# A change to a kernel

A Trainium2 kernel in raw Bass. Each change is traced through the code before it is run; then its result is given, and at the end why.

## The inputs

From the reference program:

~~~python
kernel_name = 'mk_recurrent_d2_jaxref_r8_bb9a08'
~~~

The reference program's inputs, by name, type and shape:

~~~text
L0_attn_x: float32 [2, 1024, 512]
L0_attn_w_gate: float32 [1376, 512]
L0_attn_w_up: float32 [1376, 512]
L0_attn_w_down: float32 [512, 1376]
L0_ffn_weight: float32 [512, 512]
L0_ffn_bias: float32 [512]
L1_attn_Win: float32 [64, 512]
L1_attn_bin: float32 [64]
L1_attn_ln1_w: float32 [4, 64]
L1_attn_ln1_b: float32 [4, 64]
L1_attn_phz_re: float32 [4, 64]
L1_attn_phz_im: float32 [4, 64]
L1_attn_lc_re: float32 [4, 64]
L1_attn_lc_im: float32 [4, 64]
L1_attn_sc_lin: float32 [4, 64]
L1_attn_ln2_w: float32 [4, 64]
L1_attn_ln2_b: float32 [4, 64]
L1_attn_W1: float32 [4, 256, 64]
L1_attn_b1: float32 [4, 256]
L1_attn_W2: float32 [4, 64, 256]
L1_attn_b2: float32 [4, 64]
L1_attn_lnl_w: float32 [64]
L1_attn_lnl_b: float32 [64]
L1_attn_Wout: float32 [512, 64]
L1_attn_bout: float32 [512]
L1_ffn_W: float32 [512, 512]
L1_ffn_bias: float32 [512]
L1_ffn_A: float32 [16, 16, 512]
L1_ffn_Bf: float32 [16, 512, 16]
L1_ffn_coeffs: float32 [16]
L1_ffn_scales: float32 [16]
~~~

## The kernel

This version passes the check below. Parts that the changes do not touch are left out, as marked.

~~~python
from contextlib import ExitStack
import concourse.bass as bass
from concourse import mybir
F32 = mybir.dt.float32
F32R = mybir.dt.float32r
I32 = mybir.dt.int32
I8 = mybir.dt.int8
ALU = mybir.AluOpType
ACT = mybir.ActivationFunctionType
AX_X = mybir.AxisListType.X
P = 128
EPS = 1e-5
TOKENS, HID, INNER = 2048, 512, 1376
KH = HID // P
TILES = TOKENS // P
# ... lines 16 to 35 left out
BATCH, SEQ, DIM, DFF, DEPTH, VOCAB = 2, 1024, 64, 256, 4, 512
NB = 512
HALVES = SEQ // NB
PER_HALF = TILES // HALVES
# ... lines 40 to 43 left out
(C_L1W, C_L1B, C_PR, C_PI, C_LR, C_LI, C_SCL, C_L2W, C_L2B, C_B2) = range(10)
NPAR = 10
# ... lines 46 to 53 left out
N_PAR = 2 * BATCH + 2
# ... lines 55 to 58 left out
def mixture_kernel(nc, x, wg_t, wu_t, wd_t, tern_w, ffn_bias, win_t, cols, last_cols, b1_cols,
# ... lines 60 to 66 left out
    with ExitStack() as ctx:
# ... lines 68 to 72 left out
        ps_a = psum("ps_a", [P, 3, NB])
# ... lines 74 to 102 left out
        par = over_weights(DEPTH * NPAR)
# ... lines 104 to 125 left out
        win = over_weights(KH, DIM)
# ... lines 127 to 158 left out
        def norm2_eps(dve, t0, t1):
# ... lines 160 to 165 left out
            dve.tensor_scalar(v, v, EPS, None, ALU.add).then_inc(eps2, 1)
# ... lines 167 to 175 left out
        def norm2_apply(act, n, m):
            t = 4 * ORDER[m // 4] + m % 4
            act.wait_ge(nmr_s, n)
            act.activation(xn_tile(m), x1_row(t), ACT.Identity,
                           scale=rs2[:, t:t + 1], bias=nmr[:, t:t + 1]).then_inc(xn_s, 1)
        def tables_start(pool):
            pool.wait_ge(par_in, 16 * N_PAR)
            pv = par.rearrange("p (l j) -> p l j", j=NPAR)
# ... lines 184 to 196 left out
            run(tt(t0, t0, t1, ALU.add))
# ... lines 198 to 202 left out
            run(tt(e_re, e_re, t1, ALU.add))
            run(tt(t0, lr, e_re, ALU.mult), tt(t1, li, e_im, ALU.mult),
                tt(t2, lr, e_im, ALU.mult), tt(t3, li, e_re, ALU.mult))
            run(tt(u0[:, 0, :], t0, t1, ALU.subtract), tt(t2, t2, t3, ALU.add))
            run(pool.tensor_scalar(u0[:, 1, :], t2, -1.0, None, ALU.mult))
            assert n[0] == N_START
        def tables_powers(pool, half, first, last):
# ... lines 210 to 222 left out
            for w in (2 ** j for j in range(first, last)):
# ... lines 224 to 229 left out
                run(tt(z[:, 0, :, w:2 * w], q[0], q[1], ALU.subtract),
                    tt(z[:, 1, :, w:2 * w], q[2], q[3], ALU.add),
                    tt(e_re, t0, t1, ALU.subtract), tt(e_im, t2, t2, ALU.add), tt(t3, t0, t1, ALU.add))
                run(pool.tensor_scalar(t3, t3, -1.0, 2.0, ALU.mult, ALU.add))
# ... lines 234 to 288 left out
        with ExitStack() as bctx:
# ... lines 290 to 298 left out
            w2 = sb("w2", [P, DEPTH * 2, DIM])
            b1_c = sb("b1_c", [P, DEPTH * 2])
# ... lines 301 to 304 left out
            w1 = sb("w1", [P, DEPTH, DFF])
# ... lines 306 to 396 left out
        last_in = sem("last_in")
# ... lines 398 to 418 left out
        bc_ps = sem("bc_ps")
        bc_s = sem("bc_s")
        ln_cent = by_half("ln_cent")
        ln_xc = by_half("ln_xc")
# ... lines 423 to 427 left out
        ln_bc = by_half("ln_bc")
        ln_y = by_half("ln_y")
        ln_o = by_half("ln_o")
# ... lines 431 to 447 left out
        bank2 = [ps_a[:, 2, :], ps_b[:, 0, :]]
        bankg = [ps_b[:, 1, :], ps_b[:, 2, :]]
        bankx = [ps_t[:, 0, :], ps_t[:, 1, :]]
        FF = 2 * 4
        N_LAST = 1 + BATCH + BATCH
        HALF_TILES = TILES // BATCH // HALVES
        ORDERED = [8 * b + HALF_TILES * c + j for c in range(HALVES) for j in range(HALF_TILES)
                   for b in range(BATCH)]
# ... lines 456 to 462 left out
        STEP_ENDS = [sum(sum(fill) for fill in FILLS[:phase + 1]) for phase in range(len(FILLS))]
        def gates_ended(phase, *spots):
            tiles = []
            for spot in spots:
                done = STEP_ENDS[phase] - sum(FILLS[phase][spot:])
                tiles += [k for k in range(TILES) if done < (k + 1) * (PRODUCTS + 1) <= done + FILLS[phase][spot]]
            return tiles
        def gates_begun(phase):
            return [k for k in range(TILES)
                    if STEP_ENDS[phase - 1] <= k * (PRODUCTS + 1) < STEP_ENDS[phase]]
        def cs(c):
            return slice(c * NB, (c + 1) * NB)
        def pcol(l, j):
            return par[:, NPAR * l + j:NPAR * l + j + 1]
        def mixing(phase):
            return phase // 2, phase % 2
        def feeding(phase):
            return (phase - 1) // 2, (phase - 1) % 2
        def decays(c):
            return bank2[c][:, 0:1]
        def up_bank(c, u):
            return (bankx + [bank1[1 - c], bank2[c]])[u]
        def output_bank(m):
            banks = [bank2[0], bankg[1], bankx[0], bankx[1], bank1[0], bank2[0], bankx[0], bankx[1],
                     bank1[0], bank2[0], bank1[1], bankx[0], bankx[1], bankg[0], bankg[1], bank2[1]]
            return banks[m]
        TOKEN_BANK = (0, 1, 2, 3, 4, 5, 0, 1, 4, 5, 0, 6, 4, 5, 0, 6)
        def token_bank(i):
            return ([bank2[1]] + bankg + [bank2[0]] + bankx + [bank1[1]])[TOKEN_BANK[i]]
        def takes_on_vector(i):
            return i in (1, 3) if i < PER_HALF else i < PER_HALF + 4
# ... lines 494 to 500 left out
        def tables(engine, passed, l, first, last):
# ... lines 502 to 509 left out
            steps = ((t, ci, fi, ALU.mult), (co, cr, fr, ALU.mult), (co, co, t, ALU.subtract),
                     (t, ci, fr, ALU.mult), (si, cr, fi, ALU.mult), (si, si, t, ALU.add))
# ... lines 512 to 518 left out
        def _(sp):
# ... lines 520 to 544 left out
            def second_layer():
                sp.wait_ge(gate_done, TILES)
                for b in range(BATCH):
                    for dst, src in ((par, cols), (par_last, last_cols)):
                        sp.dma_start(dst[b * DIM:(b + 1) * DIM, :], src).then_inc(par_in, 16)
# ... lines 550 to 582 left out
            sp.dma_start(b1_c[:], b1_cols).then_inc(last_in, 16)
            sp.wait_ge(row_out, 16)
            sp.wait_ge(rows_zero, 1)
            for n in range(2):
                for r in range(0, P if n else DIM, 32):
# ... lines 588 to 590 left out
            for b in range(BATCH):
                sp.dma_start(w1[b * DIM:(b + 1) * DIM, :, :], w1_t.rearrange("l p n -> p l n")
                             ).then_inc(last_in, 16)
            for b in range(BATCH):
                sp.dma_start(wout[b * DIM:(b + 1) * DIM, :], wout_t).then_inc(last_in, 16)
# ... lines 596 to 601 left out
        def _(pool):
# ... lines 603 to 620 left out
            def residual(p, t, resident=False):
# ... lines 622 to 625 left out
                pool.tensor_tensor(row, xres[:, t, 0:HID], gate2[:, t, :], ALU.add).then_inc(x1_ready, 1)
# ... lines 627 to 664 left out
            for b in range(BATCH):
                half = slice(b * DIM, (b + 1) * DIM)
                make(pool.memset(center[half, half], -1.0 / DIM))
                make(pool.memset(means[half, b:b + 1], 1.0 / DIM))
            make(pool.tensor_tensor(center, center, ident[:], ALU.add))
# ... lines 670 to 674 left out
            for k in range(ER // P):
                pool.tensor_scalar(f_b[:, k, :], f_b[:, k, :], f_w[:, 0, k:k + 1], 0.0,
                                   ALU.mult, ALU.add).then_inc(fold_b, 1)
# ... lines 678 to 692 left out
            def turn_real(l, c):
                pool.wait_ge(cv_wi[c], l + 1)
                settled(pool, pool_passed)
                pool.tensor_tensor(w_re[:, cs(c)], y[:, cs(c)], rot[:, l, 0, :], ALU.mult).then_inc(cv_wr[c], 1)
            def back_imaginary(l, c):
                pool.wait_ge(cv_ui[c], l + 1)
                pool.tensor_tensor(w_im[:, cs(c)], u_im[:, cs(c)], rot[:, l, 1, :], ALU.mult).then_inc(cv_b[c], 1)
            def last_sum(m):
                if on_pool(m):
                    t = ORDERED[m]
                    pool.wait_ge(o_used, m + 1)
                    pool.tensor_tensor(x1_row(t), g2[:, slot(t), :], x1_row(t), ALU.add).then_inc(o_pool, 1)
# ... lines 705 to 716 left out
            for phase in range(1, PHASES - 2):
                l, c = mixing(phase)
                k, d = feeding(phase)
# ... lines 720 to 724 left out
                tables_some(6 + 3 * phase, 9 + 3 * phase)
# ... lines 726 to 734 left out
        def _(act):
# ... lines 736 to 785 left out
            def search(p, n):
# ... lines 787 to 791 left out
                if n == 0:
                    act.activation(c, below[:, 1:2], ACT.Identity, bias=c,
# ... lines 794 to 797 left out
                if n == STEPS - 1:
                    act.activation(cand_up[:], width_a[:, STEPS:STEPS + 1], ACT.Identity,
# ... lines 800 to 803 left out
                act.activation(cand[:, 1:2], side[:], ACT.Identity, bias=c,
# ... lines 805 to 877 left out
            for m in range(PER_HALF):
# ... lines 879 to 884 left out
            def squares(q, c):
# ... lines 886 to 889 left out
                act.activation(sq[:, cs(c)], bank1[c] if q % 2 else h[:, cs(c)], ACT.Square).then_inc(ln_sq[c], 1)
            def centered(q, c):
                act.activation(h[:, cs(c)], bank1[c], ACT.Copy).then_inc(ln_xc[c], 1)
            def norm_out(q, c, func, w, b):
                act.wait_ge(ln_y[c], q + 1)
                act.activation(y[:, cs(c)], xc[:, cs(c)], func, scale=w, bias=b).then_inc(ln_o[c], 1)
# ... lines 896 to 901 left out
                act.wait_ge(down_done, LAST_DOWN)
                act.wait_ge(xt_v if takes_on_vector(i) else xt_a, taken(i))
                act.activation(xs_hi[:, k % SPLIT, :, :], xt[:, i, :].rearrange("p (k n) -> p k n", k=KH),
                               ACT.Copy).then_inc(xs_h, 1)
            def hidden(l, c, u):
                act.wait_ge(f_full, FF * l + 4 * c + u + 1)
                act.activation(hs[c][:, u, :], up_bank(c, u), ACT.Silu,
                               bias=b1_c[:, 2 * l + u // 2:2 * l + u // 2 + 1]).then_inc(f_free, 1)
            def weights_high(k):
                act.wait_ge(free, k + 1)
                act.activation(weff_hi[:, k, :], f_wt[:, k, :], ACT.Copy).then_inc(weff_h, 1)
            zt_high(PAIRS, 2)
            zt_high(PAIRS, 3)
            act.wait_ge(full, KH)
            for m in range(PER_HALF, PER_HALF + 2):
                norm2_apply(act, 1, m)
            zt_high(PAIRS, 4)
            for m in range(PER_HALF + 2, LOADED):
                norm2_apply(act, 1, m)
            for k in range(2):
                weights_high(k)
            zt_high(PAIRS, 5)
            take_tile(0)
            take_tile(2)
            for k in range(2, KH):
                weights_high(k)
            act.wait_ge(tb, N_RAD)
            act.activation(rho[:], rad, ACT.Tanh).then_inc(rho_s, 1)
            act.wait_ge(mk, N_MK)
            act.activation(ones_r[:], ones, ACT.Copy).then_inc(rows_r, 1)
            for i in range(4, PER_HALF):
                take_tile(i)
            for k in range(2):
                gate_hi(k)
            act.wait_ge(rows_in, 16 * 6)
            act.activation(row_r[:], row_f[:], ACT.Copy).then_inc(rows_r, 1)
            squares(0, 0)
            for k in range(2, 4):
                gate_hi(k)
            for m in range(LOADED, TILES):
                norm2_apply(act, 2, m)
            act.wait_ge(par_in, 16 * N_PAR)
            norm_out(0, 0, ACT.Silu, pcol(0, C_L1W), pcol(0, C_L1B))
            for i in range(LOADED, TILES):
                take_tile(i)
            gate(0)
            for phase in range(1, PHASES - 2):
                l, c = mixing(phase)
                k, d = feeding(phase)
                q, n = 2 * l, 2 * k + 1
                squares(q, c)
                squares(n, d)
                centered(n, d)
                for t in gates_ended(phase - 1, 5) + gates_ended(phase, 0, 1):
                    if t:
                        gate(t)
# ... lines 958 to 968 stand in the diff
                    gate(t)
                for t in gates_begun(phase + 1):
                    if t >= SPLIT:
                        gate_hi(t)
            squares(2 * DEPTH, 0)
            squares(2 * DEPTH - 1, 1)
            centered(2 * DEPTH - 1, 1)
            for t in gates_ended(PHASES - 3, 5):
                gate(t)
# ... lines 978 to 984 stand in the diff
            gate(TILES - 2)
            for j in range(4):
                act.wait_ge(ln_y[1], 2 * DEPTH + j + 1)
                act.activation(y[:, sc(1, j)], xc[:, sc(1, j)], ACT.Identity, scale=par_last[:, 0:1],
                               bias=par_last[:, 1:2]).then_inc(ln_o[1], 1)
            gate(TILES - 1)
        @block.vector
        def _(dve):
            def split_lo(u):
                dve.wait_ge(w_hi, u + 1)
                dve.tensor_tensor(units[u][3], slot_ap(u), units[u][2].bitcast(F32),
                                  ALU.subtract).then_inc(w_lo, 1)
            def xt_low(p, t):
                dve.wait_ge(xt_h, 2 * p + t + 1)
                dve.tensor_tensor(xt_lo[:, t, :], ps_t[:, t, :], xt_hi[:, t, :].bitcast(F32),
                                  ALU.subtract).then_inc(xt_l, 1)
            def norm_stats(p):
                dve.wait_ge(x_in, 16 * (p + 1))
                for t in range(2):
                    dve.bn_stats(stats[:, t, :], xin[:, t, :]).then_inc(ln_st, 1)
                for t in range(2):
                    dve.wait_ge(ln_st, 2 * p + t + 1)
                    settled(dve, dve_passed)
                    dve.bn_aggr(mv[:, t, :], stats[:, t, :]).then_inc(ln_mv, 1)
                dve.wait_ge(ln_mv, 2 * p + 2)
                dve.tensor_scalar(var_eps[:], mv[:, :, 1], EPS, None, ALU.add).then_inc(ln_ve, 1)
            def norm_apply(p):
                dve.wait_ge(ln_rs, p + 1)
                for t in range(2):
                    dve.tensor_scalar(xin[:, t, :], xin[:, t, :], mv[:, t, 0:1], rstd[:, t:t + 1],
                                      ALU.subtract, ALU.mult).then_inc(xn_ready, 1)
            for t, loaded, made in ((0, x_first, ve_first), (1, x_in, ln_ve)):
                dve.wait_ge(loaded, 16)
                dve.bn_stats(stats[:, t, :], xin[:, t, :]).then_inc(ln_st, 1)
                dve.wait_ge(ln_st, t + 1)
                settled(dve, dve_passed)
                dve.bn_aggr(mv[:, t, :], stats[:, t, :]).then_inc(ln_mv, 1)
                dve.wait_ge(ln_mv, t + 1)
                dve.tensor_scalar(var_eps[:, t:t + 1], mv[:, t, 1:2], EPS, None, ALU.add).then_inc(made, 1)
                if t == 0:
                    dve.wait_ge(rs_first, 1)
                    dve.tensor_scalar(xin[:, 0, :], xin[:, 0, :], mv[:, 0, 0:1], rstd[:, 0:1],
                                      ALU.subtract, ALU.mult).then_inc(xn_ready, 1)
            split_lo(0)
            xt_low(0, 0)
            split_lo(1)
            dve.wait_ge(ln_rs, 1)
            dve.tensor_scalar(xin[:, 1, :], xin[:, 1, :], mv[:, 1, 0:1], rstd[:, 1:2],
                              ALU.subtract, ALU.mult).then_inc(xn_ready, 1)
            split_lo(2)
            split_lo(3)
            xt_low(0, 1)
            for u in range(4, N_GU):
                split_lo(u)
            def ternary_thresholds():
# ... lines 1040 to 1070 left out
            def halve(p, n):
# ... lines 1072 to 1080 left out
                dve.tensor_scalar(junk_d[:], k_buf[:, 0, :], c, -float(DROP),
                                  ALU.is_lt, ALU.add, accum_out=e).then_inc(cnt_dve, 1)
                dve.wait_ge(cnt_dve, STEPS * p + n + 1)
                if n == 0:
                    dve.wait_ge(wid_ready, p + 1)
                    dve.scalar_tensor_tensor(out=c, in0=e, scalar=width_d[:, 0:1], in1=c,
                                             op0=ALU.mult, op1=ALU.add).then_inc(cand_ready, 1)
# ... lines 1088 to 1092 left out
                dve.tensor_tensor(c, cand_low[:], rise[:], ALU.add).then_inc(cand_ready, 1)
# ... lines 1094 to 1110 left out
            def choose(p, t):
# ... lines 1112 to 1120 left out
                step(dve.tensor_scalar(rank_t, at_most[:, t:t + 1], 0.5, 0.25, ALU.mult, ALU.add))
# ... lines 1122 to 1125 left out
                step(dve.tensor_reduce(tau_t, pick_t, AX_X, ALU.add))
                step(dve.tensor_scalar(pick_t, top_t, tau_t, None, ALU.is_gt))
                step(dve.tensor_reduce(above_t, pick_t, AX_X, ALU.add))
# ... lines 1129 to 1145 left out
            def exact_choice(t):
# ... lines 1147 to 1151 left out
                with dve.Fori(0, 31):
                    dve.tensor_tensor(cand_bits[:], lo_bits[:], bit[:], ALU.bitwise_or)
                    dve.drain()
                    dve.tensor_scalar(junk_d[:], keys, cand_bits[:].bitcast(F32),
                                      -float(DROP), ALU.is_lt, ALU.add, accum_out=above_t)
# ... lines 1157 to 1165 left out
                dve.tensor_scalar(junk_d[:], keys, tau_t, -float(DROP), ALU.is_lt, ALU.add,
# ... lines 1167 to 1170 left out
                dve.tensor_tensor_scan(seen, one[:].to_broadcast([P, INNER]), seen, 0.0,
                                       ALU.mult, ALU.add)
# ... lines 1173 to 1192 left out
            def q_bias(p, t, back):
# ... lines 1194 to 1196 left out
                dve.tensor_tensor(gate2[:, t, :], ps_b[:, t, :], bias_b[:], ALU.add).then_inc(q_biased, 1)
# ... lines 1198 to 1232 left out
            def add_weights(k):
                dve.wait_ge(full, k + 1)
                dve.tensor_tensor(f_wt[:, k, :], bankf[k % 2], f_wt[:, k, :], ALU.add).then_inc(free, 1)
# ... lines 1236 to 1288 left out
                    zt_low(p, 5)
                choose(p, 0)
            def pair(p, begun=False):
                pair_start(p, True, begun)
                if not begun:
                    xt_low(p + 1, 0)
                    down_gate(p, 1)
                largest_under(p, 1, True)
                for t in range(2):
                    q_bias(p, t, True)
                mask(p, 0)
                choose(p, 1)
                xt_low(p + 1, 1)
                sum_stats(p)
            def last_pair(p):
                pair_start(p, False, False)
                down_gate(p, 1)
                mask(p, 0)
                norm2_eps(dve, 0, LOADED)
                under(p, 1, True)
                zt_low(p + 1, 0)
                zt_low(p + 1, 1)
                largest(p, 1)
                norm2_negated(dve, 1, 0, LOADED)
                add_weights(0)
                choose(p, 1)
                for t in range(2):
                    q_bias(p, t, True)
                add_weights(1)
                mask(p, 1)
                zt_low(p + 1, 2)
                add_weights(2)
                add_weights(3)
                zt_low(p + 1, 3)
                sum_stats(p, resident=True)
                zt_low(p + 1, 4)
                down_gate(p + 1, 0)
            first_pair()
            pair(1, begun=True)
            with dve.Fori(2, PAIRS - 1) as p:
                pair(p)
            last_pair(PAIRS - 1)
            def take_tile(i):
                dve.wait_ge(down_done, covered_until(i))
                dve.wait_ge(xt_ps, i + 1)
                dve.tensor_copy(xt[:, i, :], token_bank(i)).then_inc(xt_v, 1)
            def h_in(c):
                dve.wait_ge(h_ps[c], 1)
                dve.tensor_scalar(h[:, cs(c)], bank1[c], bias_c[:, DEPTH:], None, ALU.add).then_inc(h_ready[c], 1)
            def variance(q, c):
                dve.wait_ge(ln_var[c], q + 1)
                dve.tensor_scalar(lnv[:, c, :], bank2[c][:, 0:8], EPS, None, ALU.add).then_inc(ln_v[c], 1)
            def widen(q, c):
                dve.wait_ge(ln_r[c], q + 1)
                dve.tensor_copy(sq[:, cs(c)].rearrange("p (t d) -> p t d", d=DIM),
                                lnr[:, c, :].rearrange("p (t o) -> p t o", o=1).to_broadcast([P, 8, DIM])
# ... lines 1345 to 1359 stand in the diff
                dve.wait_ge(cv_d[c], l + 1)
                dve.wait_ge(ready[c], l + 1)
                j = int(imaginary)
                if c == 0:
                    first = u0[:, j, l:l + 1]
                else:
                    dve.wait_ge(cy, 2 * l + 2)
                    first = carry[:, j:j + 1]
                dve.tensor_tensor_scan(u[:, cs(c)], decays(c).to_broadcast([P, NB]), w[:, cs(c)],
                                       first, ALU.mult, ALU.add).then_inc(done[c], 1)
            def turn_back(l, c):
                dve.wait_ge(cv_ur[c], l + 1)
                dve.scalar_tensor_tensor(out=w_re[:, cs(c)], in0=u_re[:, cs(c)], scalar=pcol(l, C_SCL),
                                         in1=rot[:, l, 0, :], op0=ALU.mult, op1=ALU.mult).then_inc(cv_a[c], 1)
            def add_real(l, c):
                dve.wait_ge(cv_a[c], l + 1)
                dve.tensor_tensor(h[:, cs(c)], h[:, cs(c)], w_re[:, cs(c)], ALU.add).then_inc(cv_ab[c], 1)
            def hand_over(l):
                a, b = u_re[:, NB - 1:NB], u_im[:, NB - 1:NB]
                re, im = e_c[:, 0, l:l + 1], e_c[:, 1, l:l + 1]
                dve.wait_ge(cv_ui[0], l + 1)
                dve.tensor_scalar(part[:, 0:1], a, re, None, ALU.mult).then_inc(cy_t, 1)
                dve.tensor_scalar(part[:, 1:2], a, im, None, ALU.mult).then_inc(cy_t, 1)
                dve.wait_ge(cy_t, 2 * l + 2)
                dve.scalar_tensor_tensor(out=carry[:, 0:1], in0=b, scalar=im, in1=part[:, 0:1],
                                         op0=ALU.mult, op1=ALU.add).then_inc(cy, 1)
                dve.scalar_tensor_tensor(out=carry[:, 1:2], in0=b, scalar=re, in1=part[:, 1:2],
                                         op0=ALU.mult, op1=ALU.subtract).then_inc(cy, 1)
            def into_h(l, c):
                dve.wait_ge(cv_ab[c], l + 1)
                dve.wait_ge(cv_b[c], l + 1)
                dve.scalar_tensor_tensor(out=h[:, cs(c)], in0=w_im[:, cs(c)], scalar=pcol(l, C_SCL),
                                         in1=h[:, cs(c)], op0=ALU.mult, op1=ALU.add).then_inc(h_ready[c], 1)
            def fed(l, c):
                dve.wait_ge(ff_2[c], l + 1)
                dve.scalar_tensor_tensor(out=h[:, cs(c)], in0=bank1[c], scalar=bias_c[:, l:l + 1],
                                         in1=h[:, cs(c)], op0=ALU.add, op1=ALU.add).then_inc(h_ready[c], 1)
            def residual(m):
                if not on_pool(m):
                    t = ORDERED[m]
                    dve.wait_ge(o_used, m + 1)
                    dve.tensor_tensor(x1_row(t), g2[:, slot(t), :], x1_row(t), ALU.add).then_inc(o_dve, 1)
            def output(m):
                t = ORDERED[m]
                dve.wait_ge(o_ps, m + 1)
                dve.tensor_tensor(g2[:, slot(t), :], output_bank(m), g2[:, slot(t), :], ALU.mult).then_inc(o_used, 1)
            def gate_lo(k):
                t = ORDERED[k]
                dve.wait_ge(xs_h, k + 1)
                dve.tensor_tensor(xs_lo[:, k % SPLIT, :, :], xt[:, slot(t), :].rearrange("p (k n) -> p k n", k=KH),
                                  xs_hi[:, k % SPLIT, :, :].bitcast(F32), ALU.subtract).then_inc(xs_l, 1)
            def weight_means(w, at, n, loaded, count, done):
                mean = off[:, at:at + n]
                dve.wait_ge(loaded, count)
                dve.tensor_reduce(mean, w, AX_X, ALU.add).then_inc(done, 1)
                dve.wait_ge(done, 1)
                dve.tensor_scalar(mean, mean, -1.0 / DIM, None, ALU.mult).then_inc(done, 1)
            def take_means(w, at, n, done):
                mean = off[:, at:at + n]
                dve.wait_ge(done, 2)
                dve.tensor_tensor(w, w, mean.rearrange("p (n o) -> p n o", o=1).to_broadcast([P, n, DIM]),
                                  ALU.add).then_inc(done, 1)
            def token_stats(j):
                t = TILES - 2 + j
                dve.wait_ge(x1_ready, t + 1)
                dve.bn_stats(stats2[:, j, :], x1_row(t)).then_inc(x1_bn, 1)
            def token_means():
                for j in range(2):
                    t = TILES - 2 + j
                    dve.wait_ge(x1_bn, t + 1)
                    dve.bn_aggr(x1[:, t, HID:ROW], stats2[:, j, :]).then_inc(x1_mv, 1)
            weight_means(win, 0, KH, win_in, 16, win_s)
            take_means(win, 0, KH, win_s)
            take_tile(1)
            zt_low(PAIRS, 5)
            for k in range(2):
                weights_low(k)
            take_tile(3)
            for k in range(2, KH):
                weights_low(k)
            dve.wait_ge(bc_ps, 1)
            dve.tensor_copy(bias_c[:], bank2[0][:, 0:DEPTH + 1]).then_inc(bc_s, 1)
            tables(dve, dve_passed, 0, 0, 6)
            down_gate(PAIRS, 1)
            token_stats(0)
            dve.wait_ge(bc_s, 1)
            h_in(0)
            token_stats(1)
            token_means()
            norm2_eps(dve, LOADED, TILES)
            take_tile(PER_HALF)
            variance(0, 0)
            norm2_negated(dve, 2, LOADED, TILES)
            for i in range(PER_HALF + 1, PER_HALF + 3):
                take_tile(i)
            widen(0, 0)
            take_tile(PER_HALF + 3)
            weight_means(w2[:], KH, 2 * DEPTH, w2_in, 16, w2_s)
            normed(0, 0)
            dve.wait_ge(rho_s, 1)
            decay(0, 0)
            gate_lo(0)
            for phase in range(PHASES - 2):
                l, c = mixing(phase)
                k, d = feeding(phase)
                feeds = phase > 0
                q, n = 2 * l, 2 * k + 1
                if feeds:
                    begun = gates_begun(phase)
                    variance(q, c)
                    for t in begun[:1]:
                        gate_lo(t)
                    variance(n, d)
                    for t in begun[1:]:
                        gate_lo(t)
                    widen(q, c)
                    normed(q, c)
                    decay(l, c)
                    widen(n, d)
                turn_imaginary(l, c)
# ... lines 1480 to 1486 stand in the diff
                add_real(l, c)
                into_h(l, c)
                if feeds:
                    fed(k, d)
                if c == 0:
                    hand_over(l)
# ... lines 1493 to 1498 stand in the diff
            variance(2 * DEPTH, 0)
            gate_lo(TILES - 3)
            variance(2 * DEPTH - 1, 1)
            gate_lo(TILES - 2)
            widen(2 * DEPTH, 0)
# ... lines 1504 to 1510 stand in the diff
            fed(DEPTH - 1, 1)
            output(2)
            output(3)
            variance(2 * DEPTH, 1)
            residual(3)
            output(4)
            widen(2 * DEPTH, 1)
            output(5)
            dve.wait_ge(ln_bc[1], 2 * DEPTH + 1)
            for j in range(4):
                normed_part(j)
            output(6)
            output(7)
            for m in range(PER_HALF, TILES):
                output(m)
                if m > PER_HALF:
                    residual(m - 1)
            residual(TILES - 1)
        @block.tensor
        def _(pe):
            def x_transpose(p, t):
                pe.wait_ge(xn_ready, 2 * p + t + 1)
                for k in range(KH):
                    last = pe.transpose(ps_t[:, t, k * P:(k + 1) * P], xin[:, t, k * P:(k + 1) * P], ident[:])
                last.then_inc(xt_psum, 1)
            def project(p, t, hi, lo, bank, done, unit0, between=None, at=2):
                for k in range(KH):
                    if isinstance(between, dict):
                        if k in between:
                            between[k]()
                    elif k == at and between is not None:
                        between()
                    first = isinstance(p, int) and p == 0 and t == 0
                    xh, xl = xt_hi[:, t, k * P:(k + 1) * P], xt_lo[:, t, k * P:(k + 1) * P]
                    for n, (xs, ws) in enumerate(((xh, hi), (xh, lo), (xl, hi))):
                        if first and n < 2:
                            pe.wait_ge(w_lo if n else w_hi, unit0 + k + 1)
                        elif first and k == 0:
                            pe.wait_ge(xt_l, 1)
                        for c, (c0, c1) in enumerate(NCOL):
                            last = pe.matmul(bank[:, c, 0:c1 - c0], xs, ws[:, k, c0:c1],
                                             start=(k == 0 and n == 0), stop=(k == KH - 1 and n == 2))
                last.then_inc(done, 1)
            def zt_transpose(p, i):
                n = 2 * NG * (p - 1) + i
                t, (c0, c1) = i // NG, GROUPS[i % NG]
                pe.wait_ge(mask_ready, 2 * (p - 1) + t + 1)
                if isinstance(p, int) and p == PAIRS:
                    if i in (0, 2):
                        pe.wait_ge(flag_in, 2 * p - 1 + i // 2)
                elif isinstance(p, int) and p == 1:
                    if i in (0, 2):
                        pe.wait_ge(flag_in, 1 + i // 2)
                elif i == 0:
                    pe.wait_ge(flag_in, 2 * p)
# ... lines 1566 to 1717 left out
            zt_transpose(last, 4)
            def tokens(i):
                if i in (0, 1):
                    pe.wait_ge(q_biased, TILES)
                elif i in (2, 3):
                    pe.wait_ge(free, KH)
                elif i in (4, 5):
                    pe.wait_ge(zt_l, LAST_DOWN - 5 + i)
                elif i == PER_HALF + 3:
                    pe.wait_ge(down_out, TILES)
                held = [j for j in range(i) if TOKEN_BANK[j] == TOKEN_BANK[i]]
                if held:
                    pe.wait_ge(xt_v if takes_on_vector(held[-1]) else xt_a, taken(held[-1]))
                pe.wait_ge(xn_s, i + 1)
                for k in range(KH):
                    last = pe.transpose(token_bank(i)[:, k * P:(k + 1) * P], xn_tile(i)[:, k * P:(k + 1) * P],
                                        ident[:])
                last.then_inc(xt_ps, 1)
            def center_biases():
                pe.wait_ge(xt_v, taken(3))
                pe.wait_ge(mk, N_MK)
                pe.wait_ge(par_in, 16 * N_PAR)
                pe.matmul(bank2[0][:, 0:DEPTH], center,
                          par.rearrange("p (l j) -> p l j", j=NPAR)[:, :, C_B2], start=True, stop=True)
                pe.matmul(bank2[0][:, DEPTH:DEPTH + 1], center, par_last[:, 2:3],
                          start=True, stop=True).then_inc(bc_ps, 1)
            def project_in(c):
                pe.wait_ge(win_s, 3)
                last_take = (c + 1) * PER_HALF - 1
                pe.wait_ge(xt_a, sum(not takes_on_vector(i) for i in range(last_take + 1)))
                pe.wait_ge(xt_v, sum(takes_on_vector(i) for i in range(last_take + 1)))
                if c == 0:
                    pe.wait_ge(down_out, TILES - 1)
                for k in range(KH):
                    for b in range(BATCH):
                        s0 = slot((b * SEQ + c * NB) // P)
                        last = pe.matmul(bank1[c][b * DIM:(b + 1) * DIM, :], win[:, k, :],
                                         xt[:, s0:s0 + NB // P, k * P:(k + 1) * P],
                                         start=(k == 0), stop=(k == KH - 1))
                last.then_inc(h_ps[c], 1)
            def center_rows(q, c):
                pe.wait_ge(h_ready[c], q + 1)
                pe.matmul(bank1[c], center, h[:, cs(c)], start=True, stop=True).then_inc(ln_cent[c], 1)
            def variances(q, c):
                if q == 0 and c == 0:
                    pe.wait_ge(bc_s, 1)
                pe.wait_ge(ln_sq[c], q + 1)
                for j in range(4):
                    last = pe.matmul(bank2[c][:, 2 * j:2 * j + 2],
                                     sq[:, c * NB + j * P:c * NB + (j + 1) * P], means,
                                     start=True, stop=True)
                last.then_inc(ln_var[c], 1)
            def spread(q, c):
                pe.wait_ge(ln_w[c], q + 1)
                for j in range(4):
# ... lines 1773 to 1778 stand in the diff
                    pe.wait_ge(rows_r, 2)
                    pe.matmul(bankg[k % 2], ones_r[:], row_r[:, 0, :], start=False, stop=True).then_inc(g_full, 1)
                    return
                if n == 0:
                    pe.wait_ge(xs_h, k + 1)
                    if k >= 2:
                        pe.wait_ge(g_done, k - 1)
                    if k == TILES - 1:
                        pe.wait_ge(o_used, 2)
                if n == 2 * KH:
                    pe.wait_ge(xs_l, k + 1)
                j = n % KH
                xs, ws = ((xs_hi, weff_hi), (xs_hi, weff_lo), (xs_lo, weff_hi))[n // KH]
                pe.matmul(bankg[k % 2], xs[:, k % SPLIT, j, :], ws[:, j, :], start=(n == 0), stop=False)
            def up_unit(l, c, u):
                b, m = u % 2, u // 2
                rows = slice(b * DIM, (b + 1) * DIM)
                i = FF * l + 4 * c + u
                if i >= 4:
                    pe.wait_ge(f_free, i - 3)
                pe.matmul(up_bank(c, u), w1[rows, l, m * P:(m + 1) * P], y[rows, cs(c)],
                          start=True, stop=True).then_inc(f_full, 1)
            def down_unit(l, c, u):
                b, m = u % 2, u // 2
                pe.wait_ge(f_free, FF * l + 4 * c + u + 1)
                last = pe.matmul(bank1[c][b * DIM:(b + 1) * DIM, :], w2[:, 2 * l + m, :], hs[c][:, u, :],
                                 start=(m == 0), stop=(m == 1))
                if u == 3:
                    last.then_inc(ff_2[c], 1)
            def output_bias(m):
                rows = slice((m % BATCH) * DIM, (m % BATCH + 1) * DIM)
                if m in (1, 13, 14):
                    pe.wait_ge(g_done, {1: TILES - 2, 13: TILES - 1, 14: TILES}[m])
                elif 2 <= m <= 4:
                    pe.wait_ge(f_free, FF * DEPTH - 6 + m)
                elif m == 15:
                    pe.wait_ge(ln_y[1], 2 * DEPTH + 4)
                elif 5 <= m <= 9:
                    pe.wait_ge(o_used, {5: 1, 6: 3, 7: 4, 8: 5, 9: 6}[m])
                elif m == 10:
                    pe.wait_ge(h_ready[1], 2 * DEPTH + 1)
                elif m > 10:
                    pe.wait_ge(o_used, m - 4)
                if m == 14:
                    pe.wait_ge(o_used, 2)
                pe.matmul(output_bank(m), ones_r[rows, :], row_r[rows, 1, :], start=True, stop=False)
            def output(m):
                t = ORDERED[m]
                b, j = t // (TILES // BATCH), t % (TILES // BATCH)
                rows = slice(b * DIM, (b + 1) * DIM)
                pe.matmul(output_bank(m), y[rows, j * P:(j + 1) * P], wout[rows, :],
                          start=False, stop=True).then_inc(o_ps, 1)
            steps = iter(range(TILES * (PRODUCTS + 1)))
            def gates(n):
                for _ in range(n):
                    gate_step(next(steps))
            for i in range(2):
                tokens(i)
            down(last, 3)
            zt_transpose(last, 5)
            for i in range(2, 4):
                tokens(i)
            down(last, 4)
            for i in range(4, 6):
                tokens(i)
            center_biases()
            for i in range(6, PER_HALF):
                tokens(i)
            down(last, 5)
            project_in(0)
            for i in range(PER_HALF, PER_HALF + 4):
                tokens(i)
            variances(0, 0)
            gates(2 * KH)
            spread(0, 0)
            for i in range(LOADED, LOADED + 2):
                tokens(i)
            gates(KH + 1)
            for i in range(LOADED + 2, TILES):
# ... lines 1858 to 1863 stand in the diff
                k, d = feeding(phase)
                fill = FILLS[phase]
                q, n = 2 * l, 2 * k + 1
                center_rows(n, d)
                gates(fill[0])
                variances(q, c)
                variances(n, d)
# ... lines 1871 to 1884 stand in the diff
                for u in range(4):
                    up_unit(k, d, u)
                gates(fill[4])
                for u in range(4):
                    down_unit(k, d, u)
                gates(fill[5])
            for m in range(2, 4):
                output_bias(m)
                output(m)
            variances(2 * DEPTH, 1)
            output_bias(4)
            output(4)
            gates(7)
            output_bias(5)
            output(5)
            spread(2 * DEPTH, 1)
            gates(4)
            for m in range(6, 8):
                output_bias(m)
                output(m)
            gates(9)
            for m in range(8, 11):
                output_bias(m)
# ... lines 1908 to 1914 stand in the diff
def layout(**inputs):
    import numpy as np
    a = {k: np.asarray(v) for k, v in inputs.items()}
    def t(name):
        return np.ascontiguousarray(a[name].T)
    def l1(name):
        return a["L1_attn_" + name]
    per_layer = ["ln1_w", "ln1_b", "phz_re", "phz_im", "lc_re", "lc_im", "sc_lin", "ln2_w", "ln2_b", "b2"]
    data = {
        "x": a["L0_attn_x"].reshape(TOKENS, HID),
        "wg_t": t("L0_attn_w_gate"), "wu_t": t("L0_attn_w_up"), "wd_t": t("L0_attn_w_down"),
        "tern_w": a["L0_ffn_weight"], "ffn_bias": a["L0_ffn_bias"],
        "win_t": t("L1_attn_Win"),
        "cols": np.stack([l1(n) for n in per_layer], axis=1).transpose(2, 0, 1).reshape(DIM, DEPTH * NPAR),
        "last_cols": np.stack([l1("lnl_w"), l1("lnl_b"), l1("bin")], axis=1),
        "b1_cols": l1("b1").reshape(DEPTH * DFF // P, P).T,
        "w1_t": l1("W1").transpose(0, 2, 1), "w2_t": l1("W2").transpose(0, 2, 1),
        "wout_t": t("L1_attn_Wout"), "bout": l1("bout"),
        "f1_w_t": t("L1_ffn_W"), "f1_bias": a["L1_ffn_bias"],
        "f1_a": a["L1_ffn_A"].reshape(ER, HID),
        "f1_b_t": a["L1_ffn_Bf"].transpose(0, 2, 1).reshape(ER, HID),
        "f1_mix": np.stack([np.repeat(a["L1_ffn_" + n], RANK).reshape(ER // P, P) for n in ("coeffs", "scales")])
        .transpose(2, 0, 1),
    }
    return {name: np.ascontiguousarray(value) for name, value in data.items()}
def kernel(**inputs):
    import concourse.bacc as bacc
    from concourse.bass_utils import run_bass_kernel_spmd
    nc = bacc.Bacc("TRN2", target_bir_lowering=False, num_devices=1)
    arrays, args = {}, []
    for name, value in layout(**inputs).items():
        arrays["in_" + name] = value
        args.append(nc.dram_tensor("in_" + name, value.shape, mybir.dt.from_np(value.dtype),
                                   kind="ExternalInput").ap())
    out = nc.dram_tensor("out_0", (TOKENS, HID), F32, kind="ExternalOutput").ap()
    _program(nc, args, out)
    r = run_bass_kernel_spmd(nc, [arrays], core_ids=[0])
    return r.results[0]["out_0"].reshape(2, TOKENS // 2, HID)
~~~

## The check

Each version is built for the chip and then run in the instruction-level simulator with its race detector on. The run must end, and the outputs must be finite and agree with the reference within bounds. A version can fail by a data race, a semaphore race, a deadlock, NaN or inf, wrong values, a read of memory that it has not written, or a refusal by the build. The simulator fills memory that was never written with NaN and refuses most reads of bytes that still belong to an earlier tile. The race detector takes semaphore waits and drains, with what follows from them, as order. Queue order serves between TensorE's matmuls and transposes, except in the row-tile case below; on another engine it does not order a compute instruction's write after an earlier compute instruction's read, whatever the distance. It also counts as data races, when nothing orders them, two engines on one PSUM bank and 32-partition quadrant, reads included; two matmuls from different row tiles of one tiling mode into one bank and quadrant; and two Pool instructions in which different Q7 cores both read or both write the same 16 partitions, the cores being counted from each operand's start partition. A wait on an engine's compute instruction covers its earlier compute instructions. Most reads of SBUF or PSUM bytes last written under another tensor's name are refused, padding included.

## Change 1, to the kernel above

~~~diff
--- before.py
+++ after.py
@@ -958,11 +958,10 @@
                 norm_out(q, c, ACT.Silu, pcol(l, C_L1W), pcol(l, C_L1B))
                 for t in gates_ended(phase, 2):
                     gate(t)
-                norm_out(n, d, ACT.Identity, pcol(k, C_L2W), pcol(k, C_L2B))
                 for t in gates_ended(phase, 3):
                     gate(t)
                 if phase == 1:
-                    act.wait_ge(last_in, 16 * N_LAST)
+                    act.wait_ge(bc_s, 2)
                 for u in range(4):
                     hidden(k, d, u)
                 for t in gates_ended(phase, 4):
@@ -978,7 +977,6 @@
             gate_hi(TILES - 1)
             norm_out(2 * DEPTH, 0, ACT.Identity, par_last[:, 0:1], par_last[:, 1:2])
             gate(TILES - 3)
-            norm_out(2 * DEPTH - 1, 1, ACT.Identity, pcol(DEPTH - 1, C_L2W), pcol(DEPTH - 1, C_L2B))
             for u in range(4):
                 hidden(DEPTH - 1, 1, u)
             squares(2 * DEPTH, 1)
@@ -1345,15 +1343,22 @@
                                 ).then_inc(ln_w[c], 1)
             def normed(q, c):
                 dve.wait_ge(ln_bc[c], q + 1)
-                if q % 2:
-                    dve.wait_ge(ln_xc[c], q // 2 + 1)
                 dve.tensor_tensor(xc[:, cs(c)], h[:, cs(c)], bank2[c], ALU.mult).then_inc(ln_y[c], 1)
+            def normed_scaled(l, c):
+                dve.wait_ge(ln_bc[c], 2 * l + 2)
+                dve.wait_ge(ln_xc[c], l + 1)
+                dve.scalar_tensor_tensor(out=y[:, cs(c)], in0=h[:, cs(c)], scalar=pcol(l, C_L2W), in1=bank2[c],
+                                         op0=ALU.mult, op1=ALU.mult).then_inc(ln_y[c], 1)
+            def norm_biases():
+                dve.wait_ge(bc_ps, 2)
+                dve.wait_ge(last_in, 16 * N_LAST)
+                dve.tensor_tensor(b1_c[:], bank2[0][:, 8:8 + 2 * DEPTH], b1_c[:], ALU.add).then_inc(bc_s, 1)
             def decay(l, c):
                 dve.wait_ge(ln_y[c], 2 * l + 1)
                 dve.tensor_copy(decays(c), rho[:, l:l + 1]).then_inc(cv_d[c], 1)
             def turn_imaginary(l, c):
                 dve.wait_ge(tb, N_SMALL + 6 * l + 6)
-                dve.wait_ge(ln_o[c], 2 * l + 1)
+                dve.wait_ge(ln_o[c], l + 1)
                 dve.tensor_tensor(w_im[:, cs(c)], y[:, cs(c)], rot[:, l, 1, :], ALU.mult).then_inc(cv_wi[c], 1)
             def scan(l, c, imaginary):
                 w, u, ready, done = (w_im, u_im, cv_wi, cv_ui) if imaginary else (w_re, u_re, cv_wr, cv_ur)
@@ -1480,7 +1485,7 @@
                 if phase == 0:
                     gate_lo(1)
                 if feeds:
-                    normed(n, d)
+                    normed_scaled(k, d)
                 scan(l, c, True)
                 scan(l, c, False)
                 turn_back(l, c)
@@ -1493,6 +1498,7 @@
                 if phase == 0:
                     h_in(1)
                     take_means(w2[:], KH, 2 * DEPTH, w2_s)
+                    norm_biases()
             def normed_part(j):
                 dve.tensor_tensor(xc[:, sc(1, j)], h[:, sc(1, j)], bank2[1][:, j * P:(j + 1) * P],
                                   ALU.mult).then_inc(ln_y[1], 1)
@@ -1504,7 +1510,7 @@
             normed(2 * DEPTH, 0)
             widen(2 * DEPTH - 1, 1)
             gate_lo(TILES - 1)
-            normed(2 * DEPTH - 1, 1)
+            normed_scaled(DEPTH - 1, 1)
             output(0)
             output(1)
             residual(1)
@@ -1773,6 +1779,15 @@
                     last = pe.transpose(bank2[c][:, j * P:(j + 1) * P],
                                         sq[:, c * NB + j * P:c * NB + (j + 1) * P], ident[:])
                 last.then_inc(ln_bc[c], 1)
+            def norm_biases():
+                pe.wait_ge(last_in, 16 * N_LAST)
+                pe.wait_ge(ln_y[0], 1)
+                for l in range(DEPTH):
+                    for m in range(2):
+                        last = pe.matmul(bank2[0][:, 8 + 2 * l + m:9 + 2 * l + m], w1[0:DIM, l, m * P:(m + 1) * P],
+                                         par.rearrange("p (l j) -> p l j", j=NPAR)[0:DIM, l, C_L2B:C_L2B + 1],
+                                         start=True, stop=True)
+                last.then_inc(bc_ps, 1)
             def gate_step(i):
                 k, n = i // (PRODUCTS + 1), i % (PRODUCTS + 1)
                 if n == PRODUCTS:
@@ -1858,6 +1873,7 @@
                 tokens(i)
             gates(4)
             project_in(1)
+            norm_biases()
             gates(9)
             for phase in range(1, PHASES - 1):
                 l, c = mixing(phase)
@@ -1871,14 +1887,16 @@
                 gates(fill[1])
                 spread(q, c)
                 gates(fill[2])
+                if phase == 1:
+                    pe.wait_ge(bc_s, 2)
                 spread(n, d)
                 gates(fill[3])
                 if l == DEPTH:
-                    pe.wait_ge(ln_o[c], q + 1)
+                    pe.wait_ge(ln_o[c], DEPTH + 1)
                     for m in range(2):
                         output_bias(m)
                         output(m)
-                pe.wait_ge(ln_o[d], n + 1)
+                pe.wait_ge(ln_y[d], n + 1)
                 if phase == 1:
                     pe.wait_ge(last_in, 16 * N_LAST)
                     pe.wait_ge(w2_s, 3)
@@ -1908,7 +1926,7 @@
             for m in range(PER_HALF, TILES):
                 if m > 10:
                     output_bias(m)
-                pe.wait_ge(ln_o[1], 2 * DEPTH + (m - PER_HALF) // BATCH + 1)
+                pe.wait_ge(ln_o[1], DEPTH + (m - PER_HALF) // BATCH + 1)
                 output(m)
 def _program(nc, args, out):
     mixture_kernel(nc, *args, out)
~~~

### Trace

1. The diff, hunk by hunk.
 - ACT phase loop: the odd-q `norm_out(n, d, ...)` goes, and the phase 1 wait on `last_in` becomes `bc_s >= 2`.
 - ACT tail: `norm_out(2 * DEPTH - 1, 1, ...)` goes.
 - DVE: `normed` loses its odd branch. `normed_scaled` writes `y` directly from `h`, `par` and `bank2[c]`. The new `norm_biases` reads `bank2[0][:, 8:16]` and updates `b1_c`. The `ln_o` count becomes l+1.
 - DVE loop and tail: `normed_scaled` replaces the odd `normed`, and `norm_biases()` runs at the end of phase 0.
 - PE: the new `norm_biases` makes eight one-column matmuls into `bank2[0]` columns 8 to 15, called after `project_in(1)`. Phase 1 gets `pe.wait_ge(bc_s, 2)` before `spread(n, d)`. The `ln_o` waits are renumbered, and the up-projection now waits on `ln_y[d]`.

2. `ln_o` counts. The only incrementers left are `norm_out` at even q and the four `normed_part` activations. For c=0, q = 0, 2, 4, 6, 8 gives counts 1 to 5. `turn_imaginary` at l=0 wants 1 and at l=3 wants 4. The tail wants DEPTH+1 = 5, met by q=8. For c=1, q = 0, 2, 4, 6 gives 4, then the parts give 5 to 8. The final loop wants 4 + (m-8)//2 + 1, so 5 for m=8 and 8 for m=15. All counts agree.

3. `ln_y` counts. `normed` and `normed_scaled` each add one, so q+1 still names the right value. `pe.wait_ge(ln_y[d], n + 1)` in phase 1 wants `ln_y[0] >= 2`, given by `normed_scaled(0, 0)`. `y` is now complete at that increment.

4. Does the DVE write of `y` collide with earlier readers? `turn_real(k, d)` on Pool reads `y[:, cs(d)]` and increments `cv_wr[d]`. The previous phase's `scan(k, d, False)` waited on `ready[d] >= k+1`, which is that semaphore. The DVE's own `turn_imaginary` read completes at `cv_wi`, waited for by the imaginary scan. `norm_out`'s ACT write is covered by `ln_o`. This closes.

5. The mathematics. Before, y = xc·w + b and hidden = W1ᵀy + b1. Now y = h·rstd·w, and W1ᵀb is added to `b1_c`. Column 2l+m of the new matmuls matches `b1_c[:, 2 * l + u // 2]`. `w1[0:DIM]` and `par[0:DIM]` both start at partition 0 with K=64, and the output is 128 partitions by 1 column. `b1_c` and `w1` are loaded under `last_in` 16*5, which counts one, two and two DMAs. The values agree.

6. Who else touches `bank2[0]` when PE runs `norm_biases`? Its waits are `last_in` and `ln_y[0] >= 1`. The latter comes from `normed(0, 0)`, the DVE read of the spread rstd. DVE continues: `decay(0, 0)` copies rho into `decays(0)`, which is `bank2[c][:, 0:1]`, so column 0 of `bank2[0]`. Then come `gate_lo(0)`, `turn_imaginary(0, 0)`, `gate_lo(1)`, `scan(0, 0, True)` and `scan(0, 0, False)`. Both scans pass `decays(c).to_broadcast([P, NB])` and so read `bank2[0]` on all partitions.

7. Is the decay write ordered before the PE writes? PE's `gates(2 * KH)` runs n=0..7 of k=0, and `gates(KH + 1)` starts at n=8, where `pe.wait_ge(xs_l, k + 1)` wants 1. That increment comes from `gate_lo(0)`, after `decay(0, 0)` on DVE. A wait covers the earlier DVE instructions, so the decay copy is ordered.

8. Are the two scans ordered before the PE writes? The next `gates(4)` runs k=1, n=0..3, and waits only `xs_h >= 2`. `xs_l >= 2` is first wanted at k=1, n=8, inside `gates(9)`, after `norm_biases`; even that would only cover `gate_lo(1)`, ahead of the scans. `project_in(1)` waits `win_s`, `xt_a` and `xt_v`. DVE's last takes are tiles 8 to 11, before phase 0, and ACT's takes depend on nothing from a scan. `last_in` comes from SP DMAs whose nearby printed waits are `row_out` and `rows_zero`; some SP lines are left out, but nothing printed makes it follow `cv_ui` or `cv_ur`. No order is found.

9. Are the scans ordered after the PE writes? They wait on `cv_d[0]`, `cv_wi[0]` or `cv_wr[0]`. Those come from the decay, `turn_imaginary` and Pool's `turn_real`, none of which follows `bc_ps >= 2`. DVE waits `bc_ps >= 2` only in its own `norm_biases`, after `hand_over(0)`. The suspicion is confirmed: PE writes columns 8 to 15 while DVE may read column 0 of the same bank and quadrants. Disjoint columns do not help, since the Trainium skill's PSUM page says that a different address in one bank and quadrant still collides.

10. A second place is phase 1. PE runs `variances(1, 0)`, writing `bank2[0][:, 0:8]`, before the new `bc_s >= 2` wait, which stands only ahead of `spread(n, d)`. Its chain goes through `h_ready[0] >= 2`, `ln_cent[0]` and `ln_sq[0] >= 2`, rooted at `into_h(0, 0)`, which comes before DVE's `norm_biases`. `variances(0, 1)` before it reaches back through `h_in(1)`, also earlier. The DVE read of `bank2[0][:, 8:16]` thus seems unordered too, subject to the left-out FILLS and what gate steps stand in between. That is a further possible bank conflict.

11. Could a hang come first? `norm_biases` on DVE needs PE's eight matmuls. Those need `ln_y[0] >= 1`, already past on DVE, and SP's loads, which do not wait on the second layer in printed lines. ACT's `bc_s >= 2` follows from that DVE operation. No cycle shows. `bc_ps` and `bc_s` each have ordered single-engine increments, so no semaphore race shows.

12. Weighing: counts and values hold. The missing order between PE's bias matmuls in `bank2[0]` and DVE's layer 0 scans reading `decays(0)` is structural and involves both engines on the same bank and quadrants. The forecast is a data race as a PSUM bank conflict, with step 10 as a second instance.

Verdict before the run: it fails with a data race (chance of passing: 6 in 100).

### Result

The version failed with a data race.

~~~text
PsumBankConflict: PSUM bank conflict (core 0): PE WRITE(ps_a) and the earlier DVE READ(ps_a) both use PSUM bank 2, partitions 0-31, and nothing orders them: the earlier instruction is DVE instruction #725 and engine PE is only synchronized with DVE instructions through #721.
Prior Instruction I-2873 : DVE TensorScalarPtr wait:S[cv_wr0]>=1 out=[dt.float32@arena_set+7310:[[17920, 128], [1, 512]]] in=[dt.float32@ps_a_set+1024:[[1536, 128], [0, 512]], dt.float32@arena_set+1109:[[17920, 128], [1, 1]], dt.float32@arena_set+5262:[[17920, 128], [1, 512]]] op0=AluOpType.mult reverse0=False op1=AluOpType.add reverse1=False apply_transpose=False is_tensor_scalar_addr=False is_scalar_tensor_tensor=True is_tensor_tensor_scan=True negate_second_output=False  update:S[cv_ur0]++1
Current Instruction I-4697 :  PE Matmult wait:S[ln_y0]>=1 out=[dt.float32@ps_a_set+1032:[[1536, 128], [1, 1]]] in=[dt.float32@arena_set+278:[[17920, 64], [1, 1]], dt.float32@w1_set:[[1024, 64], [1, 128]]] start_tensor_calc=True stop_tensor_calc=True tile_size=(64, 128) tile_position=(0, 0) 
~~~

## Trying a fix

Steps 6, 8 and 9 already found this fault: I-2873 is `scan(0, 0, False)` reading `decays(0)`, DVE #725, and I-4697 is the first `norm_biases` matmul at column 8 of bank 2, whose `ln_y0` wait covers DVE only through #721. Step 10's second conflict is mended too.

~~~diff
--- before.py
+++ after.py
@@ -1874,5 +1874,4 @@
             gates(4)
             project_in(1)
-            norm_biases()
             gates(9)
             for phase in range(1, PHASES - 1):
@@ -1882,12 +1881,14 @@
                 q, n = 2 * l, 2 * k + 1
                 center_rows(n, d)
+                if phase == 1:
+                    norm_biases()
                 gates(fill[0])
                 variances(q, c)
+                if phase == 1:
+                    pe.wait_ge(bc_s, 2)
                 variances(n, d)
                 gates(fill[1])
                 spread(q, c)
                 gates(fill[2])
-                if phase == 1:
-                    pe.wait_ge(bc_s, 2)
                 spread(n, d)
                 gates(fill[3])
~~~

`center_rows(1, 0)` waits for `h_ready[0]` at 2, from `into_h(0, 0)` after both scans, so the moved matmuls follow the reads. `bc_s` at 2 now precedes `variances(1, 0)`. DVE's wait on `bc_ps` needs only PE work before phase 1's fills, so no cycle shows. Counts stay unchanged. The remaining risk is a second fault in the left-out lines or from the removed `norm_out` calls, which the first fault may have hidden. Chance of passing: 86 in 100.

The patched version passed the check.

The pass bears out both orders together: the products follow `into_h(0, 0)`, and `variances(1, 0)` follows the read into `b1_c`. It proves neither hunk alone, and it was not run on a chip. The patch cures the fault and keeps the whole change. It gives up running the bias products beside the layer 0 scans. The wait for `ln_y[0]` inside `norm_biases` is now implied by `center_rows(1, 0)` and could go. One clause of the try is wrong: the `ln_y[0]` wait covers DVE only through `normed(0, 0)`. What PE knows beyond that comes from its earlier wait `xs_l >= 1`, which covers `decay(0, 0)` and `gate_lo(0)`, as step 7 found. The #721 of the message is the limit of all of PE's waits together, not of that one.

## Why change 1 failed

The rule is the stated check and the Trainium skill's PSUM page: two engines on one bank and quadrant collide, whatever the columns.

Before the change the scans stood in the same place, but the next PE write to this bank was `variances(1, 0)`. It follows `h_ready[0] >= 2`, behind both scans on DVE. By the same page a chip would be harmed if the accesses overlap in time, since the hardware does not arbitrate; not run.

The trace in hindsight. Steps 6 to 9 decided it, and they hold. The run settles step 8's doubt about the left-out SP lines. Step 8 also leaned on left-out ACT lines of `take_tile`. Step 10's second conflict does not hinge on the unprinted `FILLS`. Only `gates(fill[0])` runs on PE before both `variances` calls. DVE's next `gate_lo` comes after `variance(0, 1)`, which needs PE's `variances(0, 1)`, so a fill that waited for that `gate_lo` would hang instead of giving order. No printed wait of the failing version orders the two accesses, though no run shows the conflict. The patched version orders them by `bc_s >= 2` ahead of `variances(1, 0)`.

To carry over. When a change puts a new matmul output into spare columns of a PSUM bank, list every other engine's access to that bank and quadrant, small broadcast operands included, and find the wait that orders each against the new write.
